# A change to a kernel

A Trainium2 kernel in raw Bass. Each change is traced through the code before it is run; then its result is given, and at the end why.

## The inputs

From the reference program:

~~~python
kernel_name = 'mk_gnn_preln_d2_gnn_r64_27f813'
~~~

The reference program's inputs, by name, type and shape:

~~~text
x: float32 [256, 1024]
src: int32 [8448]
dst: int32 [8448]
edge_weight: float32 [8448]
L0_gnn_W_hh: float32 [2048, 1024]
L0_gnn_b_hh: float32 [1024]
L0_gnn_W_oo: float32 [2048, 1024]
L0_gnn_b_oo: float32 [1024]
L0_gnn_W_ho: float32 [2048, 1024]
L0_gnn_b_ho: float32 [1024]
L0_gnn_W_a: float32 [1024, 1]
L0_gnn_b_a: float32 [1]
L0_gnn_W_hn: float32 [2048, 1024]
L0_gnn_b_hn: float32 [1024]
L0_gnn_W_on: float32 [2048, 1024]
L0_gnn_b_on: float32 [1024]
L1_gnn_bias: float32 [1024]
~~~

## The kernel

This version passes the check below. Parts that the changes do not touch are left out, as marked.

~~~python
import concourse.bass as bass
from concourse import mybir
from contextlib import ExitStack
P = 128
N = 256
NT = N // P
D = 1024
KC = D // P
HALF = 512
E = 8448
ET = E // P
NH = 64
# ... lines 13 to 40 left out
NP = 11
NQ = 8
RING = 9
WRING = 6
# ... lines 45 to 65 left out
ROW_SLOT = ROWS_AT % NP
HN_AT = ROWS_AT + NT
HN_IN_GP = 4
HN_SLOT = [(HN_AT + k) % NP for k in range(HN_IN_GP)]
BREP_AT = HN_AT + HN_IN_GP
BREP_SLOT = BREP_AT % NP
BIASES = 5
LOW0 = 32
NEG = -3.0e38
EPS = 1e-5
TAIL = (0, 1)
# ... lines 77 to 81 left out
Q_LAST = [max(i for i, place in enumerate(Q_PLACE) if place == p) for p in range(NQ + MORE_Q)]
FREED_Q = Q_LAST[1]
# ... lines 84 to 95 left out
def gnn_block(nc, x, edge_ids, edge_w, weights, bias_rows, w_a, b_a, l1_bias, out):
# ... lines 97 to 100 left out
    h_rows = nc.dram_tensor("h_rows", (N, D), f32, kind="Internal").ap()
    p_ho = nc.dram_tensor("p_ho", (N, D), f32, kind="Internal").ap()
    q_ho = nc.dram_tensor("q_ho", (N, D), f32, kind="Internal").ap()
    p_oo = nc.dram_tensor("p_oo", (N, D), f32, kind="Internal").ap()
    q_oo = nc.dram_tensor("q_oo", (N, D), f32, kind="Internal").ap()
    by_tile = lambda t: t.rearrange("(a p) d -> p a d", p=P)
    ctx = ExitStack()
    with ctx:
        sb = lambda name, shape, dt: ctx.enter_context(nc.sbuf_tensor(name, shape, dt))
        pb = lambda name, shape, dt: ctx.enter_context(nc.psum_tensor(name, shape, dt))
        sem = lambda name: ctx.enter_context(nc.semaphore(name))
        def shared(*makes):
            with ExitStack() as part:
                return [part.enter_context(nc.sbuf_tensor(*m)) for m in makes]
        _, hsT = shared(("t_low", [P, 2, NT, D], f32), ("hsT", [P, 2, KC, P], f32))
        x1, AT, Wd, h2, h2T = shared(("x1", [P, NT, D], f32), ("AT", [P, NT, N], f32), ("Wd", [P, NT, N], f32),
                                     ("h2", [P, NT, N], f32), ("h2T", [P, NT, N], f32))
        T = sb("T", [P, 3, NT, D], f32)
        W = sb("W", [P, WSLOTS, D], f32)
# ... lines 120 to 128 stand in the diff
        RL = sb("RL", [P, LRING, 2, N], f32r)
        xs, h = shared(("xs", [P, NT, D], f32), ("h", [P, NT, D], f32))
        _, hs = shared(("gp_low", [P, NP - 2, D], f32), ("hs", [P, 2, D], f32))
        Gp = sb("Gp", [P, NP, D], f32)
        top_w = [Gp[:, slot, :] for slot in LAST_SLOT]
        hn_pairs = [Gp[:, slot:slot + 2, :] for slot in HN_SLOT[::2]]
        hn_pairs += [W[:, s:s + 2, :] for s in [(TOPS + 2 * LAST_TOP + n) % WSLOTS for n in range(0, KC - HN_IN_GP, 2)]]
        hn_w = [pair[:, i, :] for pair in hn_pairs for i in range(2)]
        q_place = [Gq[:, n, :] for n in range(NQ)] + [T[:, n // 2, n % 2, :] for n in range(MORE_Q)]
        rows_h = Gp[:, ROW_SLOT:ROW_SLOT + NT, :]
        brep = Gp[:, BREP_SLOT, :]
        wa = sb("wa", [P, D], f32)
        biases = sb("biases", [LOW0 + 32, D], f32r)
# ... lines 142 to 146 left out
        selk = sb("selk", [LOW0 + 32, 3 * NH], f32r)
# ... lines 148 to 150 left out
        zero = sb("zero", [P, HALF], bf16)
        bar = sb("bar", [P, 1], f32)
        st = sb("st", [P, NT, 2, 6], f32)
        mv = sb("mv", [P, NT, 2], f32)
# ... lines 155 to 158 left out
        minus = sb("minus", [P, 1], f32)
        unit = sb("unit", [P, 1], f32)
        warm = sb("warm", [P, 1], f32)
        lg = sb("lg", [P, 2, LOT], f32)
        lgh = sb("lgh", [P, 2, LOT], f32r)
        lgl = sb("lgl", [P, 2, LOT], f32)
        ew = sb("ew", [P, ET], f32)
        brow, = shared(("brow", [LOW0 + 32, D], f32))
        few = sb("few", [P, 2, NT, N], f32)
        pre_f, = shared(("pre_f", [P, 3, D], f32))
# ... lines 169 to 177 stand in the diff
        A = sb("A", [P, NT, N], f32)
        den = sb("den", [P, NT], f32)
        pre_pairs = [pre_f[:, 1:3, :], pre_l[:, :, :]]
        pre_pairs += [Gq[:, HALVES + n:HALVES + n + 2, :] for n in range(0, PRE_GQ, 2)] + [T[:, 1, :, :]]
        pre = [pair[:, i, :] for pair in pre_pairs for i in range(2)]
        psG = pb("psG", [P, 4, HALF], f32)
        psB = pb("psB", [P, 2, HALF], f32)
        psA = pb("psA", [P, NT, N], f32)
        psW = pb("psW", [P, NT, N], f32)
        lower, upper = slice(0, NH), slice(NH, P)
        psC = psB[:, 0, :].rearrange("p (c n) -> p c n", n=N)
        psF = psB[:, 1, :].rearrange("p (c n) -> p c n", n=N)
        psS = psB[:, 0, N:N + 2 * 6]
        whole = lambda ps: ps[:, :, :].rearrange("p c n -> p (c n)")
        hT_banks = [psB[:, 0, :], psB[:, 1, :], whole(psA), whole(psW)]
        s_x = [[sem(f"x_in{t}{half}") for half in range(2)] for t in range(NT)]
        s_zero, s_hip, s_hd = sem("zero_made"), sem("first_w_high_made"), sem("h_last_half_made")
        s_ids, s_ew, s_wa, s_small = map(sem, ("ids_in", "ew_in", "wa_in", "small_in"))
        s_w0, s_w = sem("first_w_in"), [sem(f"w_in{i}") for i in range(WPAIRS)]
        s_pre = [sem(f"early_w_in{n}") for n in range(PRE // 2)]
        s_hi, s_lo, s_wused = sem("w_high_made"), sem("w_low_made"), sem("w_used")
        s_lb, s_const, s_eps, s_pool = sem("l1_bias_in"), sem("const_made"), sem("eps_made"), sem("pool_step")
        s_idf = sem("ids_as_float")
        s_hst, s_hg = sem("h_stored"), [sem("hsrc_in"), sem("hdst_in")]
        s_tab = [sem("p_ho_stored"), sem("q_ho_stored"), sem("p_oo_stored"), sem("q_oo_stored")]
        s_gp = [sem(f"p_rows{i}") for i in range(NP)]
        s_gq = [sem(f"q_rows{i}") for i in range(NQ + MORE_Q)]
        s_sum, s_used = sem("rows_added"), sem("rows_used")
        s_v = sem("vector_step")
        s_h, s_hT, s_hTc, s_hTl, s_hTf = sem("h_made"), sem("hT_made"), sem("hT_high"), sem("hT_low"), sem("hT_copied")
        s_hsT, s_hsTc = sem("hsT_made"), sem("hsT_copied")
        s_evac = sem("unit_copied")
        s_ewh, s_bh, s_bl = sem("weights_high"), sem("biases_high"), sem("biases_low")
        s_hhc = sem("first_kind_copied")
        s_hh, s_lgh, s_lgl = sem("hh_logit"), sem("logits_high"), sem("logits_low")
        s_ohs, s_ohd = sem("src_onehot"), sem("dst_onehot")
        s_wprod, s_lprod = sem("weight_products"), sem("logit_products")
        s_counted, s_placed = sem("edges_counted"), sem("logits_placed")
        s_few, s_Lfew = sem("few_counts_copied"), sem("few_logits_copied")
        s_ef, s_exf = sem("few_exp_in"), sem("few_exp_out")
# ... lines 218 to 224 stand in the diff
        s_var, s_sd, s_nb = sem("var1"), sem("std1"), sem("norm1")
        s_half, s_evd = sem("first_rows_ready"), sem("odd_banks_copied")
        s_cm, s_fewc = sem("counts_guarded"), sem("few_counted")
        s_hn, s_hr = [sem(f"hn_weights_in{j}") for j in range(KC // 2)], sem("rows_again")
        s_top = [sem(f"last_top_in{n}") for n in range(len(LAST_SLOT))]
        s_selk = sem("kinds_of_rows")
        s_zT, s_zTc, s_stp, s_sts = sem("sumsT_made"), sem("sumsT_copied"), sem("piece_stats"), sem("stats_moved")
# ... lines 232 to 234 left out
        def _(sp):
            for t in range(NT):
                for half in range(2):
                    cols = slice(half * HALF, (half + 1) * HALF)
                    sp.dma_start(xs[:, t, cols], by_tile(x)[:, t, cols]).then_inc(s_x[t][half], 16)
            def chunk_pair(j):
                return weights[j * P:(j + 1) * P, :].rearrange("p (i d) -> p i d", d=D)
# ... lines 242 to 257 left out
            sp.dma_start(bar[:, :], b_a.broadcast_to((P, 1))).then_inc(s_small, 16)
# ... lines 259 to 261 left out
            for j in range(WPAIRS, TOPS // 2 + LATE_TOP):
# ... lines 263 to 269 left out
                elif j == WPAIRS + 2:
                    load_pre(1)
                    sp.dma_start(wa[:, :], w_a.broadcast_to((P, D))).then_inc(s_wa, 16)
# ... lines 273 to 281 left out
            def load_last(n):
                sp.wait_ge(s_used, FREED + n + 1)
                sp.dma_start(top_w[n], chunk_pair((TOPS + PRE) // 2 + LAST_TOP + n // 2)[:, n % 2, :]
                             ).then_inc(s_top[n], 16)
            def load_hn(j):
                if 2 * j < HN_IN_GP:
                    sp.wait_ge(s_used, HN_AT + 2 * j + 2)
# ... lines 289 to 291 left out
            sp.wait_ge(s_sum, LATE_TILES)
            load_top(LATE_TOP)
            sp.wait_ge(s_sum, LAST_TILES)
            for n in range(len(LAST_SLOT)):
                load_last(n)
            sp.wait_ge(s_sum, HN_TILES)
            sp.wait_ge(s_hst, 16)
            sp.wait_ge(s_used, ROWS_AT + NT)
# ... lines 300 to 313 stand in the diff
                sp.dma_start(out[rows, HALF:D], x1[place_of, 0, HALF:D]).then_inc(s_out, 16)
            sp.wait_ge(s_ylo, 2)
            sp.dma_start(out[P:N, N:D], x1[:, 1, N:D]).then_inc(s_out, 16)
            for n, t in enumerate(TAIL):
                sp.wait_ge(s_o, n + 1)
                sp.dma_start(by_tile(out)[:, t, 0:N], x1[:, t, 0:N]).then_inc(s_out, 16)
            sp.wait_ge(s_out, 16 * (2 * NT + 2))
        @block.gpsimd
        def _(pool):
            nc.gpsimd.memset(epst[:, :], EPS).then_inc(s_eps, 1)
            nc.gpsimd.memset(zero[:, :], 0.0).then_inc(s_zero, 1)
            nc.gpsimd.memset(minus[:, :], -1.0)
            nc.gpsimd.memset(unit[:, :], 1.0)
# ... lines 327 to 349 left out
            def p_rows(i):
                if i >= NP:
                    pool.wait_ge(s_used, i - NP + 1)
# ... lines 353 to 363 left out
            def q_rows(i):
                if Q_TURN[i]:
                    pool.wait_ge(s_sum, max(j for j in range(i) if Q_PLACE[j] == Q_PLACE[i]) + 1)
# ... lines 367 to 389 left out
        def _(act):
            act.wait_ge(s_eps, 1)
            nc.scalar.activation(warm[:, :], epst[:, :], ACT.Sqrt)
            def spread(t):
                act.wait_ge(s_var, t + 1)
                nc.scalar.activation(sd[:, t:t + 1], mv[:, t, 1:2], ACT.Sqrt, bias=epst[:, 0:1]).then_inc(s_sd, 1)
            def h_half(t, half):
                act.wait_ge(s_nb, t + 1)
                cols = slice(half * HALF, (half + 1) * HALF)
                nc.scalar.activation(h[:, t, cols], xs[:, t, cols], ACT.Relu, bias=nb[:, t:t + 1],
                                     scale=rs[:, t:t + 1]).then_inc(s_h, 1)
# ... lines 401 to 405 left out
            def high(q):
# ... lines 407 to 409 left out
                nc.scalar.copy(Wh[:, q % HALVES, :], W[:, q % WSLOTS, :]).then_inc(s_hi, 1)
# ... lines 411 to 413 left out
            def evac_even(unit):
                if unit:
                    act.wait_ge(s_tab[0], 32)
                for t in range(NT):
                    if t == 0:
                        act.wait_ge(s_half, unit + 1)
                    else:
                        act.wait_ge(s_wused, (unit + 1) * KC)
                    nc.scalar.copy(T[:, 0, t, 0:HALF], psG[:, 2 * t, :]).then_inc(s_evac, 1)
                    act.wait_ge(s_evac, 2 * unit + t + 1)
                    act.wait_ge(s_evd, 2 * unit + t + 1)
                    act.dma_start(by_tile((p_ho, q_ho)[unit])[:, t, :], T[:, 0, t, :]).then_inc(s_tab[unit], 16)
            def evac(jobs, table):
                act.wait_ge(s_wused, jobs)
                for b in range(2 * NT):
                    nc.scalar.copy(T[:, table, b // 2, b % 2 * HALF:(b % 2 + 1) * HALF], psG[:, b, :]
                                   ).then_inc(s_evac, 1)
            def store(copied, table, dram, stored):
                act.wait_ge(s_evac, copied)
                act.dma_start(by_tile(dram), T[:, table, :, :]).then_inc(stored, 16)
            for b in range(4):
# ... lines 435 to 437 left out
                nc.scalar.copy(hTh[:, 2 * b:2 * b + 2, :], hT_banks[b].rearrange("p (k n) -> p k n", n=N)
                               ).then_inc(s_hTc, 1)
            highs(4, 6)
            for b in range(4):
                act.wait_ge(s_hTl, b + 1)
                nc.scalar.copy(hT[:, 2 * b:2 * b + 2, :], hT_banks[b].rearrange("p (k n) -> p k n", n=N)
                               ).then_inc(s_hTf, 1)
            act.wait_ge(s_ew, 16)
            nc.scalar.copy(ewh[:, :], ew[:, :]).then_inc(s_ewh, 1)
            act.wait_ge(s_small, 48)
# ... lines 448 to 453 stand in the diff
            for r in range(4):
                highs(KC + 4 + r, KC + 5 + r)
                act.wait_ge(s_hsT, r + 1)
                nc.scalar.copy(hsT[:, r // 2, 4 * (r % 2):4 * (r % 2) + 4, :],
                               psB[:, r % 2, :].rearrange("p (k e) -> p k e", e=P)).then_inc(s_hsTc, 1)
            evac_even(1)
            for n, row in enumerate((2, 3, 2)):
                nc.scalar.copy(selk[:, n * NH:(n + 1) * NH], sel[:, row:row + 1].broadcast_to((LOW0 + 32, NH))
                               ).then_inc(s_selk, 1)
            def weight_products(first, tiles):
                for i, t in enumerate(tiles):
# ... lines 465 to 468 left out
                    for half, val in enumerate((ewh, ewl)):
                        last = nc.scalar.activation(RW[:, w % WRING, half, :], ohs[:, (first + i) % RING, :].bitcast(f32),
                                                    ACT.Copy, scale=val[:, t:t + 1].bitcast(f32))
                    last.then_inc(s_wprod, 1)
            def logit_product(g, i, half, val):
# ... lines 474 to 478 left out
                return nc.scalar.activation(RL[:, n % LRING, half, :], ohs[:, (ENTRY[g] + i) % RING, :].bitcast(f32),
                                            ACT.Copy, scale=val[:, g % 2, i:i + 1])
            def logit_products(g):
                size, first = len(LOTS[g]), LTH[LOTS[g][0]]
                if LOTS[g][0]:
                    act.wait_ge(s_used, PLACE[LOTS[g][-1]] + 1)
                else:
                    act.wait_ge(s_hh, 1)
                nc.scalar.copy(lgh[:, g % 2, 0:size], lg[:, g % 2, 0:size]).then_inc(s_lgh, 1)
                logit_product(g, 0, 0, lg)
                act.wait_ge(s_lgh, g + 1)
                for i in range(size):
                    nc.scalar.activation(lgl[:, g % 2, i:i + 1], lgh[:, g % 2, i:i + 1].bitcast(f32), ACT.Identity,
                                         bias=lg[:, g % 2, i:i + 1], scale=-1.0).then_inc(s_lgl, 1)
                for i in range(size):
                    if i:
                        logit_product(g, i, 0, lg)
                    act.wait_ge(s_lgl, first + i + 1)
# ... lines 497 to 507 stand in the diff
            for kind, bank in enumerate((psF, psC)):
                act.wait_ge(s_fewc, kind + 1)
                nc.scalar.copy(few[:, kind, :, :], bank).then_inc(s_few, 1)
            weight_products(0, EARLY)
            lot_weights(0)
            done = 0
            for g in range(NLOTS):
# ... lines 515 to 521 left out
                if g == 1:
                    act.wait_ge(s_wused, SPLIT + HH)
                    for half in range(2):
                        nc.scalar.copy(T[:, 2, 0, half * HALF:(half + 1) * HALF], psG[:, half, :]).then_inc(s_hhc, 1)
                if g == HH_LOT or g == LAST_OO:
                    act.wait_ge(s_placed, LTH[LOTS[g][-1]] + 1)
                    nc.scalar.copy(L_few[:, g // LAST_OO, :, :], psF).then_inc(s_Lfew, 1)
                done += JOBS_IN[g]
                if g - LAST_OO == 1:
                    act.wait_ge(s_ef, 1)
                    for c in range(NT):
                        nc.scalar.activation(L_few[:, :, c, :], L_few[:, :, c, :], ACT.Exp, bias=nm[:, 0, c:c + 1]
                                             ).then_inc(s_exf, 1)
                if JOBS_IN[g] and done % KC == 0 and done < JOBS:
                    u = done // KC - 1
                    if u == 0:
                        act.wait_ge(s_tab[1], 32)
                    evac(SPLIT + HH + done, u)
                    if u < 2:
                        store(8 + 4 * u, u, (p_oo, q_oo)[u], s_tab[2 + u])
            act.wait_ge(s_tab[3], 16)
            act.wait_ge(s_counted, ET)
# ... lines 544 to 557 stand in the diff
            for n, t in enumerate(TAIL):
                act.wait_ge(s_nb2, n + 1)
                nc.scalar.activation(h2[:, t, :], x1[:, t, 0:N], ACT.Relu, bias=nb[:, t:t + 1],
                                     scale=rs[:, t:t + 1]).then_inc(s_h2, 1)
            for n, t in enumerate(TAIL):
                act.wait_ge(s_h2T, n + 1)
                nc.scalar.copy(h2T[:, :, t * P:(t + 1) * P], psB[:, t, 0:N].rearrange("p (j n) -> p j n", n=P)
                               ).then_inc(s_h2Tc, 1)
        @block.vector
        def _(dve):
            steps = [0]
            def mark(ins):
                steps[0] += 1
                ins.then_inc(s_v, 1)
                return steps[0]
            def chain(ins):
                dve.wait_ge(s_v, mark(ins))
            def half_stats(t, b):
                dve.wait_ge(s_x[t][b], 16)
                chain(nc.vector.bn_stats(st[:, t, b, :], xs[:, t, b * HALF:(b + 1) * HALF]))
            def variance(t):
                nc.vector.bn_aggr(mv[:, t, :], st[:, t, :, :].rearrange("p b s -> p (b s)")).then_inc(s_var, 1)
            def norm(t):
                dve.wait_ge(s_sd, t + 1)
                chain(nc.vector.reciprocal(rs[:, t:t + 1], sd[:, t:t + 1]))
                nc.vector.scalar_tensor_tensor(out=nb[:, t:t + 1], in0=mv[:, t, 0:1], scalar=-1.0, in1=rs[:, t:t + 1],
                                               op0=ALU.mult, op1=ALU.mult).then_inc(s_nb, 1)
# ... lines 585 to 594 left out
            nc.vector.tensor_scalar(h[:, 1, HALF:D], h[:, 1, HALF:D], 0.0, None, ALU.max).then_inc(s_hd, 1)
            def low(q):
# ... lines 597 to 600 left out
                nc.vector.tensor_tensor(Wl[:, q % HALVES, :], W[:, q % WSLOTS, :], Wh[:, q % HALVES, :].bitcast(f32),
                                        ALU.subtract).then_inc(s_lo, 1)
            def h_low(b):
                dve.wait_ge(s_hTc, b + 1)
                nc.vector.tensor_tensor(hTl[:, 2 * b:2 * b + 2, :], hT_banks[b].rearrange("p (k n) -> p k n", n=N),
                                        hTh[:, 2 * b:2 * b + 2, :].bitcast(f32), ALU.subtract).then_inc(s_hTl, 1)
# ... lines 607 to 611 left out
            dve.wait_ge(s_bh, 2)
            low_rows = slice(LOW0, LOW0 + 32)
            nc.vector.tensor_tensor(biases[low_rows, :], brow[low_rows, :], biases[low_rows, :].bitcast(f32),
                                    ALU.subtract).then_inc(s_bl, 1)
            def evac_odd(unit):
                if unit:
                    dve.wait_ge(s_tab[0], 32)
                for t in range(NT):
                    if t == 0:
                        dve.wait_ge(s_half, unit + 1)
                    else:
                        dve.wait_ge(s_wused, (unit + 1) * KC)
                    nc.vector.tensor_copy(T[:, 0, t, HALF:D], psG[:, 2 * t + 1, :]).then_inc(s_evd, 1)
# ... lines 625 to 643 left out
            def total(i):
                dve.wait_ge(s_gp[i % NP], 16 * (i // NP + 1))
                dve.wait_ge(s_gq[Q_PLACE[i]], 16 * (Q_TURN[i] + 1))
                nc.vector.tensor_tensor(Gp[:, i % NP, :], Gp[:, i % NP, :], q_place[Q_PLACE[i]], ALU.add).then_inc(s_sum, 1)
            def logit(i, col):
                dve.wait_ge(s_sum, i + 1)
                nc.vector.scalar_tensor_tensor(out=Gp[:, i % NP, :], in0=Gp[:, i % NP, :], scalar=0.0, in1=wa[:, :],
                                               op0=ALU.max, op1=ALU.mult, accum_out=col).then_inc(s_used, 1)
            def hh_logit(col):
                dve.wait_ge(s_hhc, 2)
                rows = T[:, 2, 0, :]
                nc.vector.scalar_tensor_tensor(out=rows, in0=rows, scalar=0.0, in1=wa[:, :], op0=ALU.max, op1=ALU.mult,
                                               accum_out=col).then_inc(s_hh, 1)
# ... lines 657 to 681 left out
            def few_inverse():
                dve.wait_ge(s_few, 2)
                chain(nc.vector.tensor_scalar(inv_few[:, :, :, :], few[:, :, :, :], 1.0, None, ALU.max))
                chain(nc.vector.reciprocal(inv_few[:, :, :, :], inv_few[:, :, :, :]))
            def few_offs(kind, c):
                dve.wait_ge(s_wused, SPLIT + HH)
                counts, off_of = few[:, kind, c, :], off_few[:, kind, c, :]
                chain(nc.vector.tensor_scalar(off_of, counts, 0.5, NEG, ALU.is_lt, ALU.mult))
                chain(nc.vector.tensor_scalar(off_of, off_of, bar[:, 0:1], None, ALU.add))
            def few_max():
                dve.wait_ge(s_Lfew, 2)
                chain(nc.vector.tensor_tensor(L_few[:, :, :, :], L_few[:, :, :, :], inv_few[:, :, :, :], ALU.mult))
                for c in range(NT):
                    last = mark(nc.vector.tensor_tensor_reduce(out=L_few[:, :, c, :], in0=L_few[:, :, c, :],
                                                               in1=off_few[:, :, c, :], scale=1.0, scalar=NEG, op0=ALU.add,
                                                               op1=ALU.max, accum_out=mx[:, 0, c:c + 1]))
                dve.wait_ge(s_v, last)
                nc.vector.tensor_scalar(nm[:, 0, :], mx[:, 0, :], -1.0, None, ALU.mult).then_inc(s_ef, 1)
# ... lines 700 to 706 stand in the diff
            evac_odd(1)
            few_inverse()
            lot_onehots(1, 0, LOT)
            lot_onehots(2, 0, 1)
            lot_start(0)
            for g in range(NLOTS):
                lot_logits(g)
                lot_start(g + 1)
                if 0 <= g - FEW_LOT < 2 * NT:
                    few_offs((g - FEW_LOT) // NT, (g - FEW_LOT) % NT)
                if g - LAST_OO == 1:
                    few_max()
                elif g - LAST_OO == 2:
                    few_sums()
            def inverse(c, c0, c1):
# ... lines 722 to 732 stand in the diff
                dve.wait_ge(s_fall, c + 1)
                chain(nc.vector.scalar_tensor_tensor(out=A[:, c, :], in0=A[:, c, :], scalar=fall[:, c:c + 1],
                                                     in1=Ex[:, c, :], op0=ALU.mult, op1=ALU.add,
                                                     accum_out=den[:, c:c + 1]))
                chain(nc.vector.tensor_scalar(den[:, c:c + 1], den[:, c:c + 1], 0.5, None, ALU.max))
# ... lines 738 to 785 stand in the diff
            for _ in range(WARM):
                nc.tensor.matmul(psG[:, 0, :], zero[:, 0:P], zero[:, :], start=True, stop=True, skip_group_check=True)
            pe.wait_ge(s_const, 1)
            for t in range(NT):
                for b in range(4):
                    if t == NT - 1 and b == 2:
                        pe.wait_ge(s_hd, 1)
                    elif b % 2 == 0:
                        pe.wait_ge(s_h, 2 * t + b // 2 + 1)
                    for i in range(2):
                        k = 2 * b + i
                        last = nc.tensor.transpose(hT_banks[b][:, (2 * i + t) * P:(2 * i + t + 1) * P],
                                                   h[:, t, k * P:(k + 1) * P], ident[:, :])
                    if t == NT - 1:
                        last.then_inc(s_hT, 1)
            def clear(bank):
                nc.tensor.matmul(bank, zero[:, 0:P], zero[:, :], start=True, stop=False, skip_group_check=True)
            def free(bank, unit):
                if unit < 2:
                    pe.wait_ge(s_evd if bank % 2 else s_evac, 2 * unit + bank // 2 + 1)
                else:
                    pe.wait_ge(s_evac, 4 * unit - 4 + bank + 1)
            def bias(row, rows, bank, unit):
                for half in range(2):
                    free(bank + half, unit)
                    nc.tensor.matmul(psG[rows, bank + half, :],
                                     selr[:, row:row + 1].broadcast_to((LOW0 + 32, rows.stop - rows.start)),
                                     biases[:, half * HALF:(half + 1) * HALF], start=True, stop=False,
                                     skip_group_check=True)
            everyone = slice(0, P)
            def split_chunk(q, k, opened):
# ... lines 817 to 824 left out
                for t, n in order:
                    if q == KC and n == 0:
                        bias(0, everyone, 2 * t, 0)
                    cols = slice(t * P, (t + 1) * P)
# ... lines 829 to 833 left out
                    for half in range(2):
                        ins = nc.tensor.matmul(psG[:, 2 * t + half, :], lhs[:, k, cols],
# ... lines 836 to 838 left out
                    if k == KC - 1 and (t, n) == (0, 2):
                        ins.then_inc(s_half, 1)
                ins.then_inc(s_wused, 1)
# ... lines 842 to 848 left out
            pe.wait_ge(s_bh, 2)
            for k in range(KC):
                split_chunk(KC + k, k, True)
                r = k
                if r < 4:
# ... lines 854 to 857 left out
                    for q in range(4):
                        kk = 4 * (r % 2) + q
                        last = nc.tensor.transpose(psB[:, r % 2, q * P:(q + 1) * P],
                                                   hs[:, r // 2, kk * P:(kk + 1) * P], ident[:, :])
                    last.then_inc(s_hsT, 1)
            def chunk_in(q):
                pe.wait_ge(s_w[q // 2 % WPAIRS], 16 * (q // WSLOTS + 1))
            def place(maps, bank, slot):
                for c in range(NT):
                    for m in maps:
                        ins = nc.tensor.matmul(bank[:, c, :], ohd[:, slot, c * P:(c + 1) * P], m,
                                               start=False, stop=False, skip_group_check=True)
                return ins
            def count(first, tiles):
                for i, t in enumerate(tiles):
# ... lines 873 to 881 left out
                    place([RW[:, w % WRING, half, :] for half in range(2)], psW, slot).then_inc(s_counted, 1)
            def early_counts():
# ... lines 884 to 887 left out
                for n, t in enumerate(EARLY):
                    last = place([ohs[:, n % RING, :]], psF if t == 0 else psC, n % RING)
                    if t in (0, OO[-1]):
                        last.then_inc(s_fewc, 1)
# ... lines 892 to 910 left out
            for step, n in enumerate(HH_ORDER):
# ... lines 912 to 918 left out
                for half in range(2):
                    last = nc.tensor.matmul(psG[:, half, :], hsT[:, c, k, :], rows[:, half * HALF:(half + 1) * HALF],
                                            start=False, stop=step == HH - 1, skip_group_check=True)
                last.then_inc(s_wused, 1)
# ... lines 923 to 930 left out
            def job(j):
                u, k = divmod(j, KC)
                if u < 3:
# ... lines 934 to 943 left out
                    for t in range(NT):
                        for half in range(2):
                            if u > 1 and k == 0:
                                free(2 * t + half, 1 + u)
                            last = nc.tensor.matmul(psG[:, 2 * t + half, :], hT[:, k, t * P:(t + 1) * P],
                                                    W[:, s, half * HALF:(half + 1) * HALF],
                                                    start=u != 1 and k == 0, stop=k == KC - 1, skip_group_check=True)
                    last.then_inc(s_wused, 1)
                    return
                q = TOPS + 2 * k
                if k == 0:
                    bias(3, everyone, 2, 4)
                    pe.wait_ge(s_selk, 3)
                    for half in range(2):
                        free(half, 4)
                        nc.tensor.matmul(psG[:, half, :], selk[:, half * NH:half * NH + P],
                                         biases[:, half * HALF:(half + 1) * HALF], start=True, stop=False,
                                         skip_group_check=True)
# ... lines 962 to 975 left out
                for half in range(2):
                    cols = slice(half * HALF, (half + 1) * HALF)
                    nc.tensor.matmul(psG[(lower, upper)[half], half, :], hT[:, k, 0:NH], hn[:, cols],
                                     start=False, stop=False, skip_group_check=True)
                    last = nc.tensor.matmul(psG[(upper, lower)[half], half, :], hT[:, k, NH:P], on[:, cols],
                                            start=False, stop=False, skip_group_check=True)
                last.then_inc(s_wused, 1)
            pe.wait_ge(s_hTf, 4)
            jobs = iter(range(JOBS))
            for g in range(1, NLOTS):
                for _ in range(JOBS_IN[g]):
# ... lines 987 to 994 left out
            def keep_busy(spare, times):
                for _ in range(times):
                    nc.tensor.matmul(spare, ident[:, :], ident[:, :], start=True, stop=True,
                                     skip_group_check=True)
            def turned(c):
                pe.wait_ge(s_alpha, c + 1)
                for j in range(NT):
                    ins = nc.tensor.transpose(psB[:, 1, c * N + j * P:c * N + (j + 1) * P], A[:, c, j * P:(j + 1) * P],
                                              ident[:, :])
                ins.then_inc(s_AT, 1)
            def sums(k):
                for j in range(NT):
# ... lines 1007 to 1016 stand in the diff
                                        hn_w[k][:, half * HALF:(half + 1) * HALF],
                                        start=False, stop=k == KC - 1, skip_group_check=True)
            def on_rows(half, j):
                return nc.tensor.matmul(psG[(upper, lower)[half], half, :], AT[:, j, NH:P],
                                        T[:, 2, j, half * HALF:(half + 1) * HALF],
                                        start=False, stop=j == NT - 1, skip_group_check=True)
            def swapped_stats():
                pe.wait_ge(s_stp, 2)
                nc.tensor.matmul(psS[:, 0:6], ident[:, :], st[:, 0, 0, :], start=True, stop=True, skip_group_check=True)
                nc.tensor.matmul(psS[lower, 6:12], ident[:, upper], st[:, 0, 1, :], start=True, stop=True,
                                 skip_group_check=True)
                nc.tensor.matmul(psS[upper, 6:12], ident[:, lower], st[:, 0, 1, :], start=True, stop=True,
                                 skip_group_check=True).then_inc(s_sts, 1)
            def h2_turned(n, t):
                pe.wait_ge(s_h2, n + 1)
                for j in range(NT):
                    ins = nc.tensor.transpose(psB[:, t, j * P:(j + 1) * P], h2[:, t, j * P:(j + 1) * P], ident[:, :])
                ins.then_inc(s_h2T, 1)
            def second_layer(n, t):
                pe.wait_ge(s_h2Tc, n + 1)
                for j in range(NT):
                    ins = nc.tensor.matmul((psW, psA)[t][:, 0, :], h2T[:, j, t * P:(t + 1) * P], Wd[:, j, :],
                                           start=False, stop=j == NT - 1, skip_group_check=True)
                ins.then_inc(s_y, 1)
            def second_bias(t):
# ... lines 1042 to 1062 stand in the diff
                    on_rows(1, i - KC)
# ... lines 1064 to 1080 stand in the diff
    from concourse.bass_utils import run_bass_kernel_spmd
    a = {k: np.asarray(v) for k, v in inputs.items()}
    D_ = 1024
    top = lambda w: a[f"L0_gnn_W_{w}"][:D_]
    bot = lambda w: a[f"L0_gnn_W_{w}"][D_:]
    cols = lambda v: v.reshape(-1, 128).T
    both = np.stack([top("on").reshape(-1, 128, D_), top("hn").reshape(-1, 128, D_)], axis=1).reshape(-1, D_)
    arrays = {
        "x": a["x"],
        "edge_ids": np.ascontiguousarray(np.stack([cols(a["src"]), cols(a["dst"])], axis=2)),
        "edge_w": np.ascontiguousarray(cols(a["edge_weight"])),
# ... lines 1092 to 1097 left out
        "l1_bias": a["L1_gnn_bias"].reshape(1, -1),
# ... lines 1099 to 1104 left out
~~~

## The check

Each version is built for the chip and then run in the instruction-level simulator with its race detector on. The run must end, and the outputs must be finite and agree with the reference within bounds. A version can fail by a data race, a semaphore race, a deadlock, NaN or inf, wrong values, a read of memory that it has not written, or a refusal by the build. The simulator fills memory that was never written with NaN and refuses most reads of bytes that still belong to an earlier tile.

## Change 1, to the kernel above

~~~diff
--- before.py
+++ after.py
@@ -120,9 +120,7 @@
         hT = sb("hT", [P, KC, N], f32)
         Wh, Wl, hTh, hTl = shared(("Wh", [P, HALVES, D], f32r), ("Wl", [P, HALVES, D], f32r),
                                   ("hTh", [P, KC, N], f32r), ("hTl", [P, KC, N], f32r))
-        _, inv, off, Z, Ex, zT = shared(("gq_low", [P, 1, D], f32), ("inv", [P, NT, N], f32),
-                                           ("off", [P, NT, N], f32), ("Z", [P, NT, N], f32), ("Ex", [P, NT, N], f32),
-                                           ("zT", [P, KC, NH], f32))
+        _, zT = shared(("gq_low", [P, 1, D], f32), ("zT", [P, KC, NH], f32))
         Gq = sb("Gq", [P, NQ, D], f32)
         RW = sb("RW", [P, WRING, 2, N], f32r)
         _, pre_l = shared(("rl_low", [P, D], f32), ("pre_l", [P, 2, D], f32))
@@ -169,9 +167,12 @@
         inv_few = sb("inv_few", [P, 2, NT, N], f32)
         L_few = sb("L_few", [P, 2, NT, N], f32)
         off_few = sb("off_few", [P, 2, NT, N], f32)
+        inv, off = few[:, 0, :, :], few[:, 1, :, :]
+        Z, Ex = inv_few[:, 0, :, :], inv_few[:, 1, :, :]
+        st1 = sb("st1", [P, 4, 6], f32)
+        nbar = sb("nbar", [P, 1], f32)
         mx = sb("mx", [P, 2, NT], f32)
         nm = sb("nm", [P, 2, NT], f32)
-        ed = sb("ed", [P, NT], f32)
         fall = sb("fall", [P, NT], f32)
         ohd = sb("ohd", [P, RING, N], f32r)
         ohs = sb("ohs", [P, RING, N], f32r)
@@ -218,7 +219,8 @@
         s_ed, s_ex, s_fall = sem("exp_in"), sem("exp_out"), sem("max_fall_out")
         s_ATd = sem("AT_copied_second")
         s_alpha = sem("A_over_den")
-        s_xlo, s_ylo = sem("x_again"), sem("tail_columns_ready")
+        s_xlo, s_xhi, s_ylo = sem("x_again0"), sem("x_again1"), sem("tail_columns_ready")
+        s_fewsum = sem("few_sums_made")
         s_AT, s_ATc, s_up = sem("AT_made"), sem("AT_copied"), [sem("update_made0"), sem("update_made1")]
         s_Wd, s_st2, s_sd2, s_nb2, s_h2 = sem("Wd_copied"), sem("var2"), sem("std2"), sem("norm2"), sem("h2_made")
         s_h2T, s_h2Tc, s_y, s_o, s_out = sem("h2T_made"), sem("h2T_copied"), sem("y_made"), sem("out_ready"), sem("out_stored")
@@ -300,14 +302,14 @@
             sp.dma_start(rows_h, by_tile(h_rows)).then_inc(s_hr, 16)
             for j in range(KC // 2):
                 load_hn(j)
-            sp.wait_ge(s_used, BREP_AT + 1)
-            sp.dma_start(brep, l1_bias.broadcast_to((P, D))).then_inc(s_lb, 16)
             sp.wait_ge(s_tab[2], 16)
             sp.wait_ge(s_sum, len(GATHERED))
-            sp.dma_start(x1[:, 1, :], x[P:N, :]).then_inc(s_xlo, 16)
             sp.dma_start(x1[:, 0, 0:HALF], x[0:P, 0:HALF]).then_inc(s_xlo, 16)
             for rows, place_of in ((lower, upper), (upper, lower)):
                 sp.dma_start(x1[place_of, 0, HALF:D], x[rows, HALF:D]).then_inc(s_xlo, 16)
+            sp.dma_start(x1[:, 1, :], x[P:N, :]).then_inc(s_xhi, 16)
+            sp.wait_ge(s_used, BREP_AT + 1)
+            sp.dma_start(brep, l1_bias.broadcast_to((P, D))).then_inc(s_lb, 16)
             sp.wait_ge(s_ylo, 1)
             sp.dma_start(out[0:P, N:HALF], x1[:, 0, N:HALF]).then_inc(s_out, 16)
             for rows, place_of in ((lower, upper), (upper, lower)):
@@ -448,6 +450,7 @@
             nc.scalar.copy(biases[:, :], brow[:, :]).then_inc(s_bh, 1)
             act.wait_ge(s_const, 1)
             nc.scalar.copy(selr[:, :], sel[:, :]).then_inc(s_bh, 1)
+            nc.scalar.activation(nbar[:, :], bar[:, :], ACT.Copy, scale=-1.0).then_inc(s_bh, 1)
             highs(6, KC + 2)
             evac_even(0)
             highs(KC + 2, KC + 4)
@@ -497,11 +500,13 @@
                     logit_product(g, i, 1, lgl).then_inc(s_lprod, 1)
             def guard_counts():
                 act.wait_ge(s_counted, ET)
-                act.wait_ge(s_sum, FREED_Q + 1)
-                nc.scalar.activation(inv[:, :, :], psC, ACT.Relu, bias=minus[:, 0:1]).then_inc(s_cm, 1)
-                nc.scalar.activation(off[:, :, :], psC, ACT.Relu, bias=unit[:, 0:1], scale=-1.0).then_inc(s_cm, 1)
+                act.wait_ge(s_fewsum, 1)
+                act.wait_ge(s_bh, 3)
+                nc.scalar.activation(inv, psC, ACT.Relu, bias=minus[:, 0:1]).then_inc(s_cm, 1)
+                nc.scalar.activation(off, psC, ACT.Relu, bias=unit[:, 0:1], scale=-1.0).then_inc(s_cm, 1)
                 act.wait_ge(s_cm, 2)
-                nc.scalar.activation(off[:, :, :], off[:, :, :], ACT.Identity, bias=bar[:, 0:1], scale=NEG).then_inc(s_cm, 1)
+                nc.scalar.activation(inv, inv, ACT.Identity, bias=minus[:, 0:1], scale=-1.0).then_inc(s_cm, 1)
+                nc.scalar.activation(off, off, ACT.Identity, bias=nbar[:, 0:1], scale=-NEG).then_inc(s_cm, 1)
             def lot_weights(g):
                 if LOTS[g][0] > OO_TILES:
                     weight_products(ENTRY[g], LOTS[g])
@@ -544,14 +549,16 @@
             nc.scalar.copy(Wd[:, :, :], psW[:, :, :]).then_inc(s_Wd, 1)
             for c in range(NT):
                 act.wait_ge(s_ed, c + 1)
-                nc.scalar.activation(Ex[:, c, :], Z[:, c, :], ACT.Exp, bias=nm[:, 1, c:c + 1]).then_inc(s_ex, 1)
-                nc.scalar.activation(fall[:, c:c + 1], ed[:, c:c + 1], ACT.Exp).then_inc(s_fall, 1)
+                nc.scalar.activation(Ex[:, c, :], Z[:, c, :], ACT.Exp, bias=nm[:, 1, c:c + 1], scale=-1.0).then_inc(s_ex, 1)
+                nc.scalar.activation(fall[:, c:c + 1], nm[:, 1, c:c + 1], ACT.Exp, bias=mx[:, 0, c:c + 1]).then_inc(s_fall, 1)
                 if c == 0:
                     act.wait_ge(s_AT, 1)
                     nc.scalar.copy(AT[:, :, 0:P], psB[:, 1, 0:N].rearrange("p (j n) -> p j n", n=P)).then_inc(s_ATc, 1)
+            for part in range(2):
+                act.wait_ge(s_zT, part + 1)
+                nc.scalar.copy(zT[:, 4 * part:4 * part + 4, :], psW[:, part, :].rearrange("p (k n) -> p k n", n=NH)
+                               ).then_inc(s_zTc, 1)
             nc.scalar.activation(warm[:, :], epst[:, :], ACT.Sqrt)
-            act.wait_ge(s_zT, 1)
-            nc.scalar.copy(zT[:, :, :], whole(psW).rearrange("p (k n) -> p k n", n=NH)).then_inc(s_zTc, 1)
             for n, t in enumerate(TAIL):
                 act.wait_ge(s_st2, n + 1)
                 nc.scalar.activation(sd[:, t:t + 1], mv[:, t, 1:2], ACT.Sqrt, bias=epst[:, 0:1]).then_inc(s_sd2, 1)
@@ -700,7 +707,7 @@
             def few_sums():
                 dve.wait_ge(s_exf, NT)
                 chain(nc.vector.tensor_tensor(L_few[:, :, :, :], L_few[:, :, :, :], few[:, :, :, :], ALU.mult))
-                chain(nc.vector.tensor_tensor(A[:, :, :], L_few[:, 0, :, :], L_few[:, 1, :, :], ALU.add))
+                nc.vector.tensor_tensor(A[:, :, :], L_few[:, 0, :, :], L_few[:, 1, :, :], ALU.add).then_inc(s_fewsum, 1)
             for n, t in enumerate(EARLY):
                 onehot(n, t)
             lot_onehots(0, 0, LOT)
@@ -722,11 +729,9 @@
                 chain(nc.vector.reciprocal(inv[:, c, c0:c1], inv[:, c, c0:c1]))
             def exp_in(c):
                 chain(nc.vector.tensor_tensor(Z[:, c, :], psA[:, c, :], inv[:, c, :], ALU.mult))
-                chain(nc.vector.tensor_tensor_reduce(out=Z[:, c, :], in0=Z[:, c, :], in1=off[:, c, :], scale=1.0,
-                                                     scalar=mx[:, 0, c:c + 1], op0=ALU.add, op1=ALU.max,
-                                                     accum_out=mx[:, 1, c:c + 1]))
-                nc.vector.tensor_scalar(nm[:, 1, c:c + 1], mx[:, 1, c:c + 1], -1.0, None, ALU.mult)
-                nc.vector.tensor_tensor(ed[:, c:c + 1], mx[:, 0, c:c + 1], mx[:, 1, c:c + 1], ALU.subtract).then_inc(s_ed, 1)
+                nc.vector.tensor_tensor_reduce(out=Z[:, c, :], in0=Z[:, c, :], in1=off[:, c, :], scale=1.0,
+                                                     scalar=nm[:, 0, c:c + 1], op0=ALU.add, op1=ALU.min,
+                                                     accum_out=nm[:, 1, c:c + 1]).then_inc(s_ed, 1)
             def alphas(c):
                 dve.wait_ge(s_ex, c + 1)
                 chain(nc.vector.tensor_tensor(Ex[:, c, :], Ex[:, c, :], psC[:, c, :], ALU.mult))
@@ -738,48 +743,56 @@
                 chain(nc.vector.reciprocal(den[:, c:c + 1], den[:, c:c + 1]))
                 nc.vector.tensor_scalar(A[:, c, :], A[:, c, :], den[:, c:c + 1], None, ALU.mult).then_inc(s_alpha, 1)
             dve.wait_ge(s_cm, 3)
-            chain(nc.vector.tensor_scalar(inv[:, :, :], inv[:, :, :], 1.0, None, ALU.add))
+            dve.wait_ge(s_ef, 1)
+            dve.wait_ge(s_fewsum, 1)
             inverse(0, 0, N)
+            inverse(1, 0, NH)
+            dve.wait_ge(s_cm, 4)
             dve.wait_ge(s_placed, ET)
             exp_in(0)
-            inverse(1, 0, P)
+            inverse(1, NH, P)
             alphas(0)
             inverse(1, P, N)
             exp_in(1)
             alphas(1)
             dve.wait_ge(s_AT, 2)
             nc.vector.tensor_copy(AT[:, :, P:N], psB[:, 1, N:2 * N].rearrange("p (j n) -> p j n", n=P)).then_inc(s_ATd, 1)
-            dve.wait_ge(s_xlo, 16 * 4)
-            def new_rows(t, half):
-                cols = slice(half * HALF, (half + 1) * HALF)
-                dve.wait_ge(s_up[t], half + 1)
-                chain(nc.vector.scalar_tensor_tensor(out=x1[:, t, cols], in0=psG[:, 2 * t + half, :], scalar=0.0,
-                                                     in1=x1[:, t, cols], op0=ALU.max, op1=ALU.add))
-            def rows_stats(t, half):
-                return nc.vector.bn_stats(st[:, t, half, :], x1[:, t, half * HALF:(half + 1) * HALF])
+            def new_rows(t, c0, c1, part):
+                dve.wait_ge(s_up[t], part + 1)
+                chain(nc.vector.scalar_tensor_tensor(out=x1[:, t, c0:c1], in0=psG[:, 2 * t + c0 // HALF, c0 % HALF:(c1 - 1) % HALF + 1],
+                                                     scalar=0.0, in1=x1[:, t, c0:c1], op0=ALU.max, op1=ALU.add))
             def norm2(n, t):
                 dve.wait_ge(s_sd2, n + 1)
                 chain(nc.vector.reciprocal(rs[:, t:t + 1], sd[:, t:t + 1]))
                 nc.vector.scalar_tensor_tensor(out=nb[:, t:t + 1], in0=mv[:, t, 0:1], scalar=-1.0,
                                                in1=rs[:, t:t + 1], op0=ALU.mult, op1=ALU.mult).then_inc(s_nb2, 1)
-            new_rows(1, 0)
-            chain(rows_stats(1, 0))
+            def quarter(q):
+                return nc.vector.bn_stats(st1[:, q, :], x1[:, 1, q * N:(q + 1) * N])
+            dve.wait_ge(s_xlo, 16 * 3)
             for half in range(2):
-                new_rows(0, half)
-                rows_stats(0, half).then_inc(s_stp, 1)
-            new_rows(1, 1)
+                new_rows(0, half * HALF, (half + 1) * HALF, half)
+                nc.vector.bn_stats(st[:, 0, half, :], x1[:, 0, half * HALF:(half + 1) * HALF]).then_inc(s_stp, 1)
+            dve.wait_ge(s_xhi, 16)
+            new_rows(1, 0, HALF, 0)
+            quarter(0)
+            quarter(1)
             dve.wait_ge(s_sts, 1)
             nc.vector.bn_aggr(mv[:, 0, :], psS).then_inc(s_st2, 1)
-            chain(rows_stats(1, 1))
-            nc.vector.bn_aggr(mv[:, 1, :], st[:, 1, :, :].rearrange("p b s -> p (b s)")).then_inc(s_st2, 1)
-            for n, t in enumerate(TAIL):
-                norm2(n, t)
+            norm2(0, 0)
+            new_rows(1, HALF, HALF + N, 1)
+            quarter(2)
+            new_rows(1, HALF + N, D, 2)
+            chain(quarter(3))
+            nc.vector.bn_aggr(mv[:, 1, :], st1[:, :, :].rearrange("p b s -> p (b s)")).then_inc(s_st2, 1)
+            norm2(1, 1)
+            def second_rows(n, t):
+                dve.wait_ge(s_y, n + 1)
+                nc.vector.tensor_tensor(x1[:, t, 0:N], x1[:, t, 0:N], (psW, psA)[t][:, 0, :], ALU.add).then_inc(s_o, 1)
+            second_rows(0, 0)
             dve.wait_ge(s_lb, 16)
             for t in TAIL:
                 nc.vector.tensor_tensor(x1[:, t, N:D], x1[:, t, N:D], brep[:, N:D], ALU.add).then_inc(s_ylo, 1)
-            for n, t in enumerate(TAIL):
-                dve.wait_ge(s_y, n + 1)
-                nc.vector.tensor_tensor(x1[:, t, 0:N], x1[:, t, 0:N], (psW, psA)[t][:, 0, :], ALU.add).then_inc(s_o, 1)
+            second_rows(1, 1)
         @block.tensor
         def _(pe):
             pe.wait_ge(s_zero, 1)
@@ -1007,10 +1020,10 @@
                     ins = nc.tensor.matmul(whole(psW)[:, k * NH:(k + 1) * NH], rows_h[:, j, k * P:(k + 1) * P],
                                            AT[:, j, 0:NH], start=j == 0, stop=j == NT - 1, skip_group_check=True)
                 return ins
-            def far_rows(half):
+            def far_rows(c0, c1):
                 for j in range(NT):
-                    ins = nc.tensor.matmul(psG[:, 2 + half, :], AT[:, j, P:N], T[:, 2, j, half * HALF:(half + 1) * HALF],
-                                           start=False, stop=j == NT - 1, skip_group_check=True)
+                    ins = nc.tensor.matmul(psG[:, 2 + c0 // HALF, c0 % HALF:(c1 - 1) % HALF + 1], AT[:, j, P:N],
+                                           T[:, 2, j, c0:c1], start=False, stop=j == NT - 1, skip_group_check=True)
                 ins.then_inc(s_up[1], 1)
             def hn_rows(half, k):
                 return nc.tensor.matmul(psG[(lower, upper)[half], half, :], zT[:, k, :],
@@ -1042,21 +1055,18 @@
                 nc.tensor.matmul((psW, psA)[t][:, 0, :], unit[0:1, 0:1].broadcast_to((1, P)), brep[0:1, 0:N],
                                  start=True, stop=False, skip_group_check=True)
             pe.wait_ge(s_Wd, 1)
-            keep_busy(psW[:, 0, 0:P], 2)
             turned(0)
             keep_busy(psW[:, 0, 0:P], 2)
             pe.wait_ge(s_ATc, 1)
             pe.wait_ge(s_evac, 16)
             pe.wait_ge(s_hr, 16)
-            for k in range(KC - 1):
-                sums(k)
-            turned(1)
-            sums(KC - 1).then_inc(s_zT, 1)
-            pe.wait_ge(s_ATd, 1)
-            far_rows(0)
-            pe.wait_ge(s_zTc, 1)
+            for k in range(KC):
+                last = sums(k)
+                if k % 4 == 3:
+                    last.then_inc(s_zT, 1)
             for i in range(KC + NT):
                 if i < KC:
+                    pe.wait_ge(s_zTc, i // 4 + 1)
                     pe.wait_ge(s_hn[i // 2], 16)
                     last = hn_rows(0, i)
                 else:
@@ -1064,17 +1074,23 @@
                 if i == KC - 1:
                     last.then_inc(s_up[0], 1)
                 last = on_rows(0, i) if i < NT else hn_rows(1, i - NT)
+                if i == 1:
+                    turned(1)
             last.then_inc(s_up[0], 1)
-            far_rows(1)
+            pe.wait_ge(s_ATd, 1)
+            far_rows(0, HALF)
             swapped_stats()
+            far_rows(HALF, HALF + N)
+            far_rows(HALF + N, D)
             pe.wait_ge(s_lb, 16)
             for t in TAIL:
                 second_bias(t)
+            h2_turned(0, 0)
+            keep_busy(psB[:, 1, N:N + P], 2)
+            second_layer(0, 0)
             keep_busy(psB[:, 1, N:N + P], 5)
-            for n, t in enumerate(TAIL):
-                h2_turned(n, t)
-            for n, t in enumerate(TAIL):
-                second_layer(n, t)
+            h2_turned(1, 1)
+            second_layer(1, 1)
 def kernel(**inputs):
     import numpy as np
     import concourse.bacc as bacc
~~~

### Trace

1. The hunks, in order.
- Allocation: inv, off, Z, Ex leave the Gq overlay and become views of `few` and `inv_few`; `st1` and `nbar` are new, `ed` is gone.
- Semaphores: `s_xhi`, `s_fewsum` are new.
- SP: the x1 reloads are split (s_xlo 48, s_xhi 16); the `brep` load moves behind them.
- ACT: `nbar` = -bar, third increment of s_bh. `guard_counts` waits s_fewsum and s_bh 3, drops `s_sum, FREED_Q + 1`, and makes four s_cm increments. Exp and fall change sign. The zT copy is split in two, one per `psW[:, part, :]`.
- DVE: `few_sums` increments s_fewsum; `exp_in` uses min; the inverse pieces and the tail are reordered; tile 1 statistics come in quarters.
- PE: s_zT is incremented after k = 3 and k = 7; `turned(1)` moves into the hn loop; `far_rows` takes column ranges; the tail is interleaved with `keep_busy`.

2. Signs. inv = -relu(count-1) - 1 = -max(count, 1), then its reciprocal. Z = psA * inv is the negated mean. off = 3e38 * relu(1-count) - bar, the negated old off, finite in fp32. The min seeded with `nm[:, 0, c]` gives nm1 = -max. Ex = exp(-Z + nm1), fall = exp(nm1 + mx0). Both equal the old values.

3. `nbar`. It reads `bar` after `act.wait_ge(s_small, 48)`. Its reader follows `act.wait_ge(s_bh, 3)`. The waits `s_bh, 2` on DVE and PE are still met by the two copies, since all three increments come from the ACT queue, which is strict FIFO.

4. Reuse of `few` and `inv_few`. Are the old readers done when ACT writes inv and off? The last DVE access to `few` is the chained multiply in `few_sums`, and the add behind it increments s_fewsum, which `guard_counts` waits for. `few_offs` and `few_inverse` are chained and come earlier. `inv_few` is last read by the chained multiply in `few_max`, and Z is first written in `exp_in(0)` on the same engine. Ex is written by ACT after s_ed. The place where `guard_counts` is called is left out, so a cycle between s_fewsum and s_exf cannot be traced from the printed lines.

5. s_cm. Values 1, 2: the two Relus. Value 3: inv finished. Value 4: off finished. `inverse(0, 0, N)` follows `dve.wait_ge(s_cm, 3)`, and `exp_in(0)` follows `dve.wait_ge(s_cm, 4)`. The pieces for c = 1 are 0:64, 64:128, 128:256, so each column is inverted once. A and nm0 are covered by the new waits on s_fewsum and s_ef.

6. zT overlay on Gq without the FREED_Q wait. The ACT copy into zT follows s_ed, which DVE increments after all its `total` and `logit` work in program order, behind later chained instructions. The gathered rows in Gq have therefore been consumed.

7. psW geometry. `psW` is `[P, NT, N]` f32: 2 × 256 × 4 = 2048 bytes per partition. With psG 4 banks, psB 2, psA 1, psW 1, the total is the 8 banks, and psW is one whole bank. `sums(k)` writes `whole(psW)[:, k * NH:(k + 1) * NH]`: k = 0 columns 0:64, k = 3 columns 192:256, k = 4 columns 256:320, k = 7 columns 448:512. The stationary operand `rows_h[:, j, k * P:(k + 1) * P]` has 128 columns, so each write covers all 128 partitions, all four quadrants.

8. Is the first zT copy kept apart from the later sums? PE runs
`last = sums(k)` and `if k % 4 == 3: last.then_inc(s_zT, 1)`.
s_zT becomes 1 when the second matmul of k = 3 completes. The loop has no wait, so k = 4 to 7 (eight matmuls) follow at once into columns 256:512. ACT, part 0: `act.wait_ge(s_zT, part + 1)` passes at 1 and the copy reads `psW[:, 0, :]`, columns 0:256 of the same bank on all partitions. The first PE wait on the copy, `pe.wait_ge(s_zTc, i // 4 + 1)`, stands after the whole sums loop. ACT's earlier waits (s_ed 1 and 2, s_AT 1) concern DVE and `turned(0)`; none of them implies that sums(4..7) are finished. The old code incremented s_zT once, after `sums(KC - 1)`. The Trainium skill, page "PSUM — Partial Sum Buffer", states that two engines on one bank and quadrant collide even at disjoint columns, and that semaphores must guard by bank rather than by address. The ACT read and eight PE writes to the psW bank are unordered: a PSUM bank conflict.

9. Part 1 waits s_zT 2 and reads columns 256:512 after all sums. `second_bias(0)` rewrites psW after `pe.wait_ge(s_zTc, 2)` was passed at i = 4. That side is ordered.

10. psB bank 1. `turned(1)` writes columns 256:512 after `pe.wait_ge(s_ATc, 1)`, so ACT's read of 0:256 is over. DVE's copy waits s_AT 2, and PE next touches the bank after `pe.wait_ge(s_ATd, 1)`. The `keep_busy` writes end before `h2_turned(1, 1)` on the same queue, and ACT reads the bank after s_h2T 2.

11. psG bank 3. `far_rows(HALF, HALF + N)` writes `psG[:, 3, 0:256]` and brings s_up[1] to 2. `far_rows(HALF + N, D)` follows with no wait and writes `psG[:, 3, 256:512]`. DVE's `new_rows(1, HALF, HALF + N, 1)` waits `s_up[1]` ≥ 2 only and reads `psG[:, 3, 0:256]`. Do the waits ahead of it help? s_sts 1 comes from `swapped_stats`, issued before both calls; s_sd2 1 comes from ACT. Neither covers the third `far_rows`. This is a second unordered pair on one bank, DVE read against PE write.

12. psB bank 0. `psS` is columns 256:268, read by `bn_aggr`. `h2_turned(0, 0)` writes 0:256 after s_h2 1, which follows s_nb2, s_sd2 and s_st2 1, the increment of that `bn_aggr`. Ordered through the chain.

13. A cycle in the tail? ACT waits s_st2 1 and 2, then s_nb2 1. DVE reaches s_st2 2 needing s_sd2 1 and s_up[1] 3, neither of which depends on h2. `second_rows(0, 0)` waits s_y 1, which needs s_h2 1, s_h2Tc 1 and s_lb, all reachable. ACT's h2 read of `x1[:, 0, 0:N]` precedes s_y 1. `turned(1)` waits s_alpha 2; `alphas(1)` needs s_ex 2, issued before the zT copies. No cycle appears. `quarter(0..2)` carry no increment, and `chain(quarter(3))` on the FIFO queue stands before the aggregate.

14. Weighing. Values, counts and operands hold in the printed lines. Two bank conflicts lack any ordering semaphore on every schedule. The psW one of step 8 is met first, the psG bank 3 one of step 11 later. The forecast is a data race reported as a PSUM bank conflict on psW.

Verdict before the run: it fails with a data race (chance of passing: 10 in 100).

### Result

The version failed with a data race.

~~~text
PsumBankConflict: PSUM bank conflict (core 0): Activation READ(psW) and the earlier PE WRITE(psW) both use PSUM bank 7, partitions 0-31, and nothing orders them: the earlier instruction is PE instruction #1119 and engine Activation is only synchronized with PE instructions through #1111.
Prior Instruction I-3862 :  PE Matmult out=[dt.float32@psW_set+448:[[512, 128], [1, 64]]] in=[dt.float32@AT_set+256:[[512, 128], [1, 64]], dt.float32@Gp_set+4992:[[11264, 128], [1, 128]]] start_tensor_calc=False stop_tensor_calc=True tile_size=(128, 128) tile_position=(0, 0)  update:S[sumsT_made]++1
Current Instruction I-1532 : ACT TensorCopy wait:S[sumsT_made]>=1 out=[dt.float32@zT_set:[[512, 128], [1, 256]]] in=[dt.float32@psW_set:[[512, 128], [1, 256]]]  update:S[sumsT_copied]++1
  Fil
~~~

## Trying a fix

Step 8 found it: Activation waits `sumsT_made` >= 1, PE #1111 (k = 3), while PE #1119 (k = 7) still writes `psW+448` in bank 7. The first copy must wait for 2. Step 11's psG bank 3 pair is mended likewise: wait 3.

~~~diff
--- before.py
+++ after.py
@@ -556,5 +556,5 @@
                     nc.scalar.copy(AT[:, :, 0:P], psB[:, 1, 0:N].rearrange("p (j n) -> p j n", n=P)).then_inc(s_ATc, 1)
             for part in range(2):
-                act.wait_ge(s_zT, part + 1)
+                act.wait_ge(s_zT, 2)
                 nc.scalar.copy(zT[:, 4 * part:4 * part + 4, :], psW[:, part, :].rearrange("p (k n) -> p k n", n=NH)
                                ).then_inc(s_zTc, 1)
@@ -780,5 +780,5 @@
             nc.vector.bn_aggr(mv[:, 0, :], psS).then_inc(s_st2, 1)
             norm2(0, 0)
-            new_rows(1, HALF, HALF + N, 1)
+            new_rows(1, HALF, HALF + N, 2)
             quarter(2)
             new_rows(1, HALF + N, D, 2)
~~~

Count 2 of `s_zT` covers every sum, and count 3 of `s_up[1]` covers both `far_rows` calls into bank 3. PE reaches both counts without waiting for the delayed readers, so no cycle arises. The split copies and their `s_zTc` counts stay. The remaining risk is a later conflict or a wrong value in the rearranged tail, which the first stop hid; the printed tail traces clean, so a pass is likely. Chance of passing: 83 in 100.

The patched version passed the check.

The pass confirms that waiting for count 2 cures the psW conflict; the psG wait was never run alone, nor the patched version on a chip. The first copy gives up its overlap with `sums(4)` to `sums(7)`, and the third `far_rows` its overlap with the `new_rows` call for columns `HALF` to `HALF + N`. "must wait for 2" is too strong: a PE wait for `s_zTc` 1 before `sums(4)` also orders the bank. PE does wait for the delayed copies before `s_up[1]` 3: `pe.wait_ge(s_zTc, i // 4 + 1)`. There is still no cycle, since PE reaches `s_zT` 2, for which the copies wait, before that wait.

## Why change 1 failed

The Trainium skill, page "PSUM — Partial Sum Buffer", gives the rule: two engines on one bank and quadrant at once collide even at disjoint columns, with error status 1004 and wrong reads. A chip can be harmed when the copy overlaps those matmuls (not run). Before the change, the single `sums(KC - 1).then_inc(s_zT, 1)` protected the copy, and psG banks 2 and 3 each took a single `far_rows` call.

The trace in hindsight. Step 8 decided it, resting on the bank size from step 7; both hold.

Step 11's conflict holds by the code, but no run reported it: the first report stops at psW, and the try mended both places together.

Step 4 rested on left-out lines for the place where `guard_counts` is called; it also did for the value of `FEW_LOT`, which places the calls of `few_offs`, and step 6 did for the calls of `total` and `logit`. The patch leaves those lines alone, so the pass of the patched version settles the cycle doubt and the reuse of `few` in step 4 and the zT overlay of step 6 for the simulator, not for the chip.

To carry over. When a PSUM evacuation is split so that one part starts while matmuls still produce the next, compute the bank of each part from the tensor's shape. Column ranges of one 2 KiB bank on the same quadrants need either an order between the read and the later matmuls, such as a wait for the bank's last matmul, or a move to different banks or quadrants.
